# A change to a kernel

A Trainium2 kernel in raw Bass for eight cores. Each change is traced through the code before it is run; then its result is given, and at the end why.

## The inputs

From the reference program:

~~~python
kernel_name = 'mk_conv_seq_d2_conv_nchw256_258f44'
~~~

The reference program's inputs, by name, type and shape, before any split over the cores:

~~~text
x: float32 [4, 256, 64, 64]
L0_conv_theta_w: float32 [128, 256]
L0_conv_theta_b: float32 [128]
L0_conv_phi_w: float32 [128, 256]
L0_conv_phi_b: float32 [128]
L0_conv_g_w: float32 [128, 256]
L0_conv_g_b: float32 [128]
L0_conv_w_w: float32 [256, 128]
L0_conv_w_b: float32 [256]
L0_conv_gamma: float32 [256]
L0_conv_beta: float32 [256]
L1_conv_theta_w: float32 [32, 256]
L1_conv_theta_b: float32 [32]
L1_conv_phi_w: float32 [32, 256]
L1_conv_phi_b: float32 [32]
L1_conv_g_w: float32 [128, 256]
L1_conv_g_b: float32 [128]
L1_conv_out_w: float32 [256, 128]
L1_conv_out_b: float32 [256]
L1_conv_gamma: float32 [1]
~~~

## The kernel

This version passes the check below. Parts that the changes do not touch are left out, as marked.

~~~python
from contextlib import ExitStack
import concourse.bass as bass
from concourse import mybir
F32 = mybir.dt.float32
F32R = mybir.dt.float32r
ALU = mybir.AluOpType
ACT = mybir.ActivationFunctionType
AX = mybir.AxisListType
CORES = 8
P = 128
B, C, HW = 4, 256, 4096
W_IMG = 64
KT = C // P
CH = 512
NC = HW // CH
NP = B * NC
TL = CH // P
J = HW // 4
JC = J // P
NT = NC * B // CORES
D = C // 8
DV = C // 2
W1 = 2 * D + DV
PCH = CH // 4
NS = NT * TL
NE = NT * TL
AHEAD = 7
EARLY = 6
LAG = 2
PRING = 4
FILL = {0: 2, 1: 3, 2: 3}
SLOTS = 2
BN_EPS = 1e-5
EXP_LN_SET = 6
XRING = 8
XTR = 6
X_LOADS = {20: 0, 22: 1, 24: 2, 26: 3, 27: 4, 28: 5, 30: 6, 31: 7}
X_SPLITS = {19: (0,), 21: (1,), 23: (2,), 27: (3,), 29: (4,), 30: (5,), 31: (6, 7)}
EARLY_CONSTS_FROM, LATE_CONSTS_FROM = 6, 16
HALVED = 3
WARM = 2
WARM_COLUMNS = 448
FIRST_STAGE, STAGE_STEP = 1, 1
LEAD = 2
OWN_Y_EARLY = {30: 0, 31: 1}
LATE_SPLITS = 24
GPRING = 4
PROJECTED = "ttttttttgggggggg"
PROJECTIONS = [("tp" if kind == "t" else "g", PROJECTED[:i].count(kind)) for i, kind in enumerate(PROJECTED)]
WEIGHT_X_STEP = PROJECTIONS[PROJECTIONS.index(("tp", NC - 1)) + 1]
BANKS_P = 4
def shift_step(m):
    return TL * m + TL + 1 - AHEAD
def shift_of(s):
    return next((m for m in range(1, NT) if shift_step(m) == s), None)
W_GH, W_GL = 0, KT * DV
W_TA = W_GL + KT * DV
W_SET = W_TA + KT * P
XW = 2 * C + 2
SYMW = C + 2
GRAM_A, GRAM_B, GRAM_C = 0, 1, 2
S_VAR, S_RT, S_S, S_H, S_CW, S_D, S_FB, S_GB, S_BT, S_BG, S_RG, S_V, S_EPS, S_W = \
    0, 2, 4, 6, 8, 12, 14, 16, 18, 19, 20, 22, 24, 26
V_WB, V_GAM, V_BETA, V_BO, V_BTP, V_BG, V_G, V_BP, V_W = 0, 2, 4, 6, 8, 9, 10, 11, 12
SYM, TEE, KAY, ZEE, COV, STAGES = 0, 1, 2, 3, 4, 5
DVE_RESULTS = STAGES - 1
SIGNS = (1.0, 1.0, 1.0, -1.0, 1.0, -1.0 / B)
NX = len(SIGNS)
U_W = 2 * B + 1
COV_W = U_W + DV
ALL_W = COV_W + U_W + 2
def nonlocal_then_attention(nc, xT_in, x, wpT, wgtT, wtb, wwT, ww, w1T, woT, bgB, cols, eye, out):
    with ExitStack() as ctx:
        def sb(name, shape, dt=F32):
            return ctx.enter_context(nc.sbuf_tensor(name, shape, dt))
        def sem(name):
            return ctx.enter_context(nc.semaphore(name))
        with nc.sbuf_tensor("xl", [P, NC, 2, KT, CH], F32) as xl_t:
            pass
        with (nc.sbuf_tensor("expT", [P, PRING, 2, CH], F32) as expT,
              nc.sbuf_tensor("pT", [P, PRING, 2, 2, CH], F32R) as pT):
# ... lines 82 to 85 left out
        ident = sb("ident", [P, P])
# ... lines 87 to 91 left out
        wo_s, bgB_s = sb("wo", [P, C]), sb("bgB", [P, DV])
        r_s = sb("r", [P, KT, DV + NX])
        s1 = sb("s1", [P, 2, KT, SYMW])
        hl = sb("hl", [P, 2, KT, SYMW])
        e_s, t1_s = sb("e", [P, KT, C]), sb("t1", [P, KT, DV])
        gb_s, k_s = sb("gb", [P, DV]), sb("k", [P, DV])
# ... lines 98 to 108 left out
        sw1_s, w32 = sb("sw1", [P, KT, W1]), sb("w32", [P, KT, W1])
        gwo = sb("gwo", [P, C])
        with (nc.sbuf_tensor("in_ring", [P, XRING, TL, C], F32) as xt_in,
              nc.sbuf_tensor("xT", [P, XTR, TL, XW], F32R) as xT_t):
# ... lines 113 to 125 left out
        psum = ctx.enter_context(nc.psum_tensor("psum", [P, 8, 512], F32))
        B_TP, B_STEP, B_O = 4, 4, 6
        def o_bank(t):
            return psum[:, B_O + t % 2]
        def slot(e):
            o = 2 * (e % SLOTS)
            return psum[:, o:o + 2]
        def shift_bank(m):
            return psum[:, B_STEP] if m == 0 else psum[:, B_STEP + 1]
# ... lines 135 to 137 left out
        consts, consts_late = sem("consts"), sem("consts_late")
# ... lines 139 to 142 left out
        mid_ev = sem("mid_ev")
        bias_row_mm, bias_row_out, theta_mm, theta_out = sem("bias_row_mm"), sem("bias_row_out"), sem("theta_mm"), sem("theta_out")
# ... lines 145 to 176 left out
        def chunk_in(n):
            return 16 * (n // XRING + (n % XRING >= HALVED))
        def split_through(n):
            return n + 1 + min(n + 1, HALVED)
        def half(h):
            return slice(h * TL // 2, (h + 1) * TL // 2)
        def xT_hi(n):
            return xT_t[:, n % XTR, :, 0:C]
        def xT_lo(n):
            return xT_t[:, n % XTR, :, C + 2:XW]
        def gram_bank(b, which):
            return psum[:, 2 + 3 * (b % 2) + which]
        def xs(p):
            return xs_t[:, p]
        def xl(p):
            return xl_t[:, p, 1]
        def smc(off, n=1, parts=P):
            return sm[0:parts, off:off + n]
        def wk(off, n):
            return wset[:, off:off + KT * n].rearrange("p (k n) -> p k n", k=KT)
        def bank(kind, p):
            return B_TP + PROJECTIONS.index((kind, p)) % BANKS_P
        def tp_bank(p):
            return bank("tp", p)
        def g_at(i):
            return PROJECTIONS[i][1] if 0 <= i < len(PROJECTIONS) and PROJECTIONS[i][0] == "g" else None
        def blocks_at(i):
            return [e for e in range(EARLY) if i == len(PROJECTIONS) - EARLY + e]
        def g_bank(p):
            return bank("g", p)
        def column_half(h):
            return slice(h * CH // 2, (h + 1) * CH // 2)
        def o_half(h):
            return psum[:, (B_O + (NT - 1) % 2, 2)[h], column_half(h)]
        def y_half(h, m):
            return psum[:, ((0, 1), (3, B_STEP))[h][m], column_half(h)]
        def pooled(ap):
            return ap.rearrange("p (r i c j) -> p r c i j", i=2, j=2, c=W_IMG // 2)
        def pool_grid(ap):
            return ap.rearrange("p (r c) -> p r c", c=W_IMG // 2)
        early_consts = ((vc[:], cols), (wpT_s[:], wpT), (wtb_s[:], wtb), (ident[:], eye), (wgtT_s[:], wgtT), (bgB_s[:], bgB))
        late_consts = ((wwT_s[:], wwT), (ww_s[:, :, 0:DV], ww), (w1T_s[:], w1T), (wo_s[:], woT))
        def stages_at(n):
            return [(b, stage) for b in range(B) for stage in range(STAGES) if NC * (b + 1) + FIRST_STAGE + STAGE_STEP * stage == n]
        def own_bank(t):
            return psum[:, (4, 2, 3, 5)[t]]
        covu_flat = covu[:].rearrange("p s c -> p (s c)")
        def u_at(b):
            return covu[:, :, 2 * b:2 * b + 3]
        block = ctx.enter_context(nc.Block())
        @block.sync
        def _(sp):
            for n in range(NP):
# ... lines 230 to 237 left out
                if 0 <= n - EARLY_CONSTS_FROM < len(early_consts):
                    sp.dma_start(*early_consts[n - EARLY_CONSTS_FROM]).then_inc(consts, 16)
                if 0 <= n - LATE_CONSTS_FROM < len(late_consts):
                    sp.dma_start(*late_consts[n - LATE_CONSTS_FROM]).then_inc(consts_late, 16)
                if n in X_LOADS:
                    p = X_LOADS[n]
                    sp.dma_start(xl(p), x_v[:, :, p * CH:(p + 1) * CH]).then_inc(xst[p], 16)
            for m in range(NT):
                sp.wait_ge(th_hi, m + 1)
                sp.dma_start(theta4[2 * D:3 * D, m].bitcast(F32), theta4[0:D, m].bitcast(F32)).then_inc(th4[m], 16)
            def load_xadd(t):
                sp.dma_start(xadd[:, t % 2], x_v[:, :, t * CH:(t + 1) * CH]).then_inc(xadd_in[t % 2], 16)
# ... lines 250 to 264 left out
        def _(pool):
            nc.gpsimd.memset(xT_t[:, :, :, C:C + 2].bitcast(F32), 1.0).then_inc(ones_set, 1)
            nc.gpsimd.memset(e_s[:], 1.0).then_inc(warm_set, 1)
            nc.gpsimd.memset(smc(S_EPS), BN_EPS)
            for i, sign in enumerate(SIGNS):
# ... lines 270 to 272 left out
            pool.wait_ge(signs_set, 1)
            pool.wait_ge(consts, 16 * len(early_consts))
            nc.gpsimd.tensor_copy(z_s[:, DV + NX:DV + NX + 1], wtb_s[:, C:C + 1])
            nc.gpsimd.tensor_scalar(theta_bias[:], theta_bias[:], wtb_s[:, C:C + 1], None, ALU.mult).then_inc(biases_set, 1)
            pool.wait_ge(biases_set, 1)
            for b in range(B):
                pool.wait_ge(s_theta_out, b + 1)
                nc.gpsimd.tensor_tensor(z_s[:, DV:DV + NX], st_s[:, DV:DV + NX], theta_bias[:], ALU.add).then_inc(z_cols, 1)
            pool.wait_ge(gram_mm, NP)
            pool.wait_ge(tr_lo, split_through(NP - 1))
            pool.wait_ge(z_cols, B)
            nc.gpsimd.memset(phi4[3 * D:3 * D + 2].bitcast(F32), 1.0).then_inc(one_rows, 1)
            pool.wait_ge(one_rows, 1)
            def keys_out(p):
                part = slice(p * PCH, (p + 1) * PCH)
                pool.wait_ge(phi_hi, p + 1)
                nc.gpsimd.tensor_scalar(phi4[0:D, part], phib[D:2 * D, p % 2], 1.0, 1.0, ALU.mult, ALU.mult).then_inc(phi_two, 1)
                pool.wait_ge(phi_two, p + 1)
                nc.gpsimd.tensor_tensor(phi4[2 * D:3 * D, part], phib[D:2 * D, p % 2], phi4[D:2 * D, part], ALU.subtract).then_inc(phi_lo, 1)
                pool.wait_ge(phi_lo, p + 1)
            for p in range(NC):
                keys_out(p)
            def probs_hi(s):
                pool.wait_ge(ex2, 2 * (s + 1))
                if s >= PRING:
                    pool.wait_ge(pv_mm, s - PRING + 1)
                nc.gpsimd.tensor_scalar(pT[:, s % PRING, 0], expT[:, s % PRING], 1.0, 1.0, ALU.mult, ALU.mult).then_inc(pt_hi, 1)
            for s in range(NS):
                probs_hi(s)
        @block.scalar
        def _(act):
            def gram_out(b):
                act.wait_ge(gram_mm, NC * (b + 1))
                if b >= 2:
                    act.wait_ge(mid_ev, DVE_RESULTS * (b - 2) + 1)
                for m in range(KT):
                    ins = nc.scalar.activation(hl[:, b % 2, m], gram_bank(b, (GRAM_A, GRAM_B)[m])[:, 0:SYMW], ACT.Copy, scale=1.0 / HW)
                ins.then_inc(gram_hl, 1)
            def image_out(b, stage):
                if stage == SYM:
                    act.wait_ge(bias_row_mm, b + 1)
                    nc.scalar.copy(gb_s[:], psum[:, 1, C:C + P]).then_inc(bias_row_out, 1)
                elif stage == TEE:
                    act.wait_ge(theta_mm, b + 1)
                    nc.scalar.copy(r_s[:, :, 0:DV], psum[:, 0, 0:C].rearrange("p (k n) -> p k n", k=KT)).then_inc(theta_out, 1)
                elif stage == KAY:
                    act.wait_ge(s_theta_mm, b + 1)
                    if b >= 1:
                        act.wait_ge(z_cols, b)
                    nc.scalar.copy(st_s[:], psum[:, 0, C:C + P + NX]).then_inc(s_theta_out, 1)
                elif stage == ZEE:
                    act.wait_ge(mid_mm, STAGES * b + ZEE + 1)
                    nc.scalar.copy(z_s[:, 0:DV], psum[:, 1, 0:DV]).then_inc(z_out, 1)
            def own_v_out():
                act.wait_ge(own_mm, 1)
                nc.scalar.copy(vt_hi[:], psum[:, 1, 0:C].rearrange("p (k n) -> p k n", k=KT)).then_inc(vt_high, 1)
                nc.scalar.copy(v_s[:], psum[:, 1, C:2 * C]).then_inc(own_ev, 1)
            def own_a_out():
                act.wait_ge(own_mm, 2)
                nc.scalar.copy(a_s[:], psum[:, 1].rearrange("p (k n) -> p k n", k=KT)).then_inc(own_ev, 1)
            def own_y_hi(t):
                act.wait_ge(vx_mm, t + 1)
                nc.scalar.copy(y_t[:, t, 0], own_bank(t)).then_inc(vx_hi, 1)
            def split_hi(p):
                act.wait_ge(xst[p], 16)
                nc.scalar.copy(xs(p)[:, 0], xl(p)).then_inc(xs_hi, 1)
            for n in range(NP):
                if n < HALVED:
                    for h in range(2):
                        act.wait_ge(xin_first[n][h], 16)
                        nc.scalar.copy(xT_hi(n)[:, half(h)], xt_in[:, n, half(h)]).then_inc(tr_hi, 1)
                    continue
                act.wait_ge(xin[n % XRING], chunk_in(n))
                if n >= XTR:
                    act.wait_ge(gram_mm, n - XTR + 1)
                nc.scalar.copy(xT_hi(n), xt_in[:, n % XRING]).then_inc(tr_hi, 1)
                if n % NC == FIRST_STAGE and n > NC:
                    gram_out(n // NC - 1)
                for b, stage in stages_at(n - LEAD):
                    image_out(b, stage)
                    if (b, stage) == (0, COV):
                        own_v_out()
                    if (b, stage) == (1, COV):
                        own_a_out()
                if n == LATE_SPLITS:
                    act.wait_ge(consts_late, 16 * len(late_consts))
                    nc.scalar.copy(w1_parts[:, :, 0:2 * D], w1T_s[:, :, DV:W1]).then_inc(w1_hi, 1)
                for p in X_SPLITS.get(n, ()):
                    split_hi(p)
            own_y_hi(0)
            gram_out(B - 1)
            own_y_hi(1)
            image_out(B - 1, SYM)
            own_y_hi(2)
            image_out(B - 1, TEE)
            own_y_hi(3)
            image_out(B - 1, KAY)
# ... lines 370 to 373 left out
            act.wait_ge(wy_mm, 1)
            nc.scalar.copy(wy_parts[:, 0:2 * D], psum[:, 1, 448:448 + 2 * D]).then_inc(wy_hi, 1)
            def weight_tp_hi():
                act.wait_ge(w_sum, 1)
                nc.scalar.copy(wk(W_TA, P)[:, :, 0:2 * D], w32[:, :, DV:W1]).then_inc(w_hi, 1)
            def weight_g_hi():
                act.wait_ge(w_sum, 2)
                nc.scalar.copy(wk(W_GH, DV), w32[:, :, 0:DV]).then_inc(w_hi, 1)
            def scaled_w():
                for m in range(KT):
                    ins = nc.scalar.activation(sww_s[:, m], ww_s[:, m, 0:DV], ACT.Copy, scale=smc(S_S + m))
                ins.then_inc(sww_ready, 1)
            def theta_hi(p):
                act.wait_ge(th_mm, p + 1)
                if p == 0:
                    act.wait_ge(bias_ev, 1)
                nc.scalar.activation(theta4[0:D, p], psum[0:D, tp_bank(p)], ACT.Identity, bias=smc(S_BT, 1, D)).then_inc(th_hi, 1)
            def phi_hi_out(p):
                act.wait_ge(phi_pool, p + 1)
                if p >= 2:
                    act.wait_ge(phi_lo, p - 1)
                for place in (phib[D:2 * D, p % 2], phi4[D:2 * D, p * PCH:(p + 1) * PCH]):
                    ins = nc.scalar.activation(place, phip[D:2 * D, p % 2], ACT.Identity, bias=sm[D:2 * D, S_BT:S_BT + 1])
                ins.then_inc(phi_hi, 1)
            def bias_g(p):
                act.wait_ge(g_raw, p + 1)
                if p == 0:
                    act.wait_ge(bias_ev, 2)
                if p >= GPRING:
                    act.wait_ge(gt_mm, p - GPRING + 1)
                nc.scalar.activation(gpool[:, p % GPRING], graw[:, p % 2], ACT.Identity, bias=smc(S_BG)).then_inc(g_bias, 1)
            def turned_g_hi(p):
                act.wait_ge(gt_mm, p + 1)
                nc.scalar.copy(gT[:, 0, p], psum[:, g_bank(p), 0:P]).then_inc(gt_hi, 1)
            def exponent1(e):
                m, r = divmod(e, TL)
                act.wait_ge(mx, e + 1)
                if r == 0 and m >= 2:
                    act.wait_ge(ln_done, m - 1)
                nc.scalar.activation(slot(e), slot(e), ACT.Exp, bias=nmax[:, m % 2, r:r + 1],
                                     accum_out=den[:, m % 2, r:r + 1]).then_inc(ex1, 1)
                if r == TL - 1:
                    act.wait_ge(ex1, e + 1)
                    if m >= 1:
                        act.wait_ge(sh_all, m)
                    nc.scalar.activation(lnden[:], den[:, m % 2], ACT.Ln).then_inc(ln_done, 1)
            def shift_row(m):
                act.wait_ge(sh_mm, m + 1)
                nc.scalar.copy(theta4[3 * D:3 * D + 2, m], shift_bank(m)[0:2]).then_inc(sh_row, 1)
            def exponent2(s):
                if s >= PRING:
                    act.wait_ge(pt_lo, s - PRING + 1)
                for jj in range(2):
                    act.wait_ge(e2_mm, 2 * s + jj + 1)
                    nc.scalar.activation(expT[:, s % PRING, jj], psum[:, B_STEP + jj], ACT.Exp).then_inc(ex2, 1)
            def attn_hi(t):
                act.wait_ge(pv_mm, TL * (t + 1))
                if t >= 1:
                    act.wait_ge(y_mm, KT * t)
                nc.scalar.copy(oh[:], o_bank(t)).then_inc(o_hi, 1)
            def attn_hi_last():
                act.wait_ge(y_mm, KT * (NT - 1))
                for h in range(2):
                    act.wait_ge(pv_mm, NS + h)
                    nc.scalar.copy(oh[:, column_half(h)], o_half(h)).then_inc(o_hi, 1)
            def weight_x_hi():
                act.wait_ge(wx_mm, 1)
                nc.scalar.copy(wxh[:], psum[:, 2, 0:C]).then_inc(wx_hi, 1)
            for i, (kind, p) in enumerate(PROJECTIONS):
                for e in blocks_at(i - 1):
# ... lines 444 to 464 left out
            for e in range(EARLY - 1, AHEAD - 1):
                exponent1(e)
            for s in range(NS + LAG + 1):
                t, q = divmod(s - LAG, TL)
                if q == 0 and 1 <= t < NT:
                    attn_hi(t - 1)
                if q == 0 and t == NT:
                    attn_hi_last()
                if s < NS:
                    exponent2(s)
                if s + AHEAD - 1 < NE:
                    exponent1(s + AHEAD - 1)
                if shift_of(s) is not None:
                    shift_row(shift_of(s))
        @block.tensor
        def _(pe):
            def split_product(o, wh, wl, vh, vl, start, stop):
                nc.tensor.matmul(o, wh, vh, start=start, stop=False)
                nc.tensor.matmul(o, wl, vh, start=False, stop=False)
                return nc.tensor.matmul(o, wh, vl, start=False, stop=stop)
            def gram(n):
                b, c = divmod(n, NC)
                if n >= HALVED:
                    pe.wait_ge(tr_lo, split_through(n))
                elif n == 0:
                    pe.wait_ge(ones_set, 1)
                if c == 0 and b >= 2:
                    pe.wait_ge(gram_ev, b - 1)
                for t in range(TL):
                    if n < HALVED and t % (TL // 2) == 0:
                        pe.wait_ge(tr_lo, 2 * n + t // (TL // 2) + 1)
                    first, last = c == 0 and t == 0, c == NC - 1 and t == TL - 1
                    own = xT_t[:, n % XTR, t]
                    low = own[:, C + 2:XW]
                    nc.tensor.matmul(gram_bank(b, GRAM_C)[:, 0:SYMW], own[:, 0:P], own[:, 0:SYMW], start=first, stop=last)
                    nc.tensor.matmul(gram_bank(b, GRAM_A)[:, 0:SYMW], low[:, 0:P], own[:, 0:SYMW], start=first, stop=False)
                    nc.tensor.matmul(gram_bank(b, GRAM_B)[:, 0:SYMW], low[:, P:2 * P], own[:, 0:SYMW], start=first, stop=last)
                    ins = nc.tensor.matmul(gram_bank(b, GRAM_A)[:, SYMW:SYMW + P + 2], own[:, P:2 * P], own[:, P:SYMW], start=False, stop=last)
                ins.then_inc(gram_mm, 1)
            def image_product(b, stage):
                if stage == SYM:
                    pe.wait_ge(gram_hl, b + 1)
                    if b == 0:
                        pe.wait_ge(consts, 16 * len(early_consts))
                    if b >= 1:
                        pe.wait_ge(mid_ev, DVE_RESULTS * b)
                    for m, k in ((0, 0), (0, 1), (1, 1)):
                        nc.tensor.transpose(psum[:, 0, m * C + k * P:m * C + (k + 1) * P], hl[:, b % 2, k, m * P:(m + 1) * P], ident[:])
                    pe.wait_ge(gram_ev, b + 1)
                    nc.tensor.transpose(psum[:, 0, C:C + P], s1[:, b % 2, 0, P:2 * P], ident[:]).then_inc(mid_mm, 1)
                    if b == 1:
                        pe.wait_ge(vt_parts, 1)
                    if 1 <= b <= 2:
                        pe.wait_ge(own_ev, b)
                    for k in range(KT):
                        nc.tensor.matmul(psum[:, 1, C:C + P], s1[:, b % 2, k, C:C + 1].to_broadcast([P, P]), wgtT_s[:, k, 0:DV],
                                         start=(k == 0), stop=False)
                    nc.tensor.matmul(psum[:, 1, C:C + P], ident[:], bgB_s[:], start=False, stop=True).then_inc(bias_row_mm, 1)
                elif stage == TEE:
                    pe.wait_ge(bias_row_out, b + 1)
                    pe.wait_ge(mid_ev, DVE_RESULTS * b + 1)
                    for m in range(KT):
                        for k in range(KT):
                            ins = nc.tensor.matmul(psum[:, 1, m * P:(m + 1) * P], e_s[:, k, m * P:(m + 1) * P], wgtT_s[:, k, 0:DV],
                                                   start=(k == 0), stop=(k == KT - 1))
                    ins.then_inc(mid_mm, 1)
                    for m in range(KT):
                        for k in range(KT):
                            ins = nc.tensor.matmul(psum[:, 0, m * P:(m + 1) * P], e_s[:, k, m * P:(m + 1) * P], wgtT_s[:, k, DV:C],
                                                   start=(k == 0), stop=(k == KT - 1))
                    ins.then_inc(theta_mm, 1)
                elif stage == KAY:
                    pe.wait_ge(mid_ev, DVE_RESULTS * b + 2)
                    for k in range(KT):
                        ins = nc.tensor.matmul(psum[:, 1, 3 * P:4 * P], wpT_s[:, k], t1_s[:, k], start=(k == 0), stop=(k == KT - 1))
                    ins.then_inc(mid_mm, 1)
                    pe.wait_ge(theta_out, b + 1)
                    for k in range(KT):
                        ins = nc.tensor.matmul(psum[:, 0, C:C + P + NX], wgtT_s[:, k, DV:C], r_s[:, k], start=(k == 0), stop=(k == KT - 1))
                    ins.then_inc(s_theta_mm, 1)
                elif stage == ZEE:
                    pe.wait_ge(s_theta_out, b + 1)
                    pe.wait_ge(mid_ev, DVE_RESULTS * b + 3)
                    nc.tensor.matmul(psum[:, 1, 0:P], st_s[:, 0:DV], k_s[:], start=True, stop=True).then_inc(mid_mm, 1)
                else:
                    pe.wait_ge(z_cols, b + 1)
                    pe.wait_ge(z_out, b + 1)
                    if b == 0:
                        pe.wait_ge(biases_set, 1)
                    nc.tensor.matmul(psum[:, 0, 0:P + NX + 1], k_s[:], z_s[:], start=True, stop=True).then_inc(mid_mm, 1)
            def own_v():
                for m in range(KT):
                    nc.tensor.matmul(psum[:, 1, m * P:(m + 1) * P], wtb_s[:, m * P:(m + 1) * P], k_s[:], start=True, stop=True)
                nc.tensor.matmul(psum[:, 1, C:2 * C], k_s[:], wtb_s[:, 0:C], start=True, stop=True).then_inc(own_mm, 1)
            def own_a():
                pe.wait_ge(consts_late, 16 * len(late_consts))
                for m in range(KT):
                    ins = nc.tensor.matmul(psum[:, 1, m * C:(m + 1) * C], wwT_s[:, m * P:(m + 1) * P], v_s[:], start=True, stop=True)
                ins.then_inc(own_mm, 1)
            def own_y(t):
                pe.wait_ge(xs_lo, t + 1)
                pe.wait_ge(vt_parts, 1)
                for k in range(KT):
                    ins = split_product(own_bank(t), vt_hi[:, k], vt_lo[:, k], xs(t)[:, 0, k], xs(t)[:, 1, k], k == 0, k == KT - 1)
                ins.then_inc(vx_mm, 1)
            pe.wait_ge(warm_set, 1)
            for _ in range(WARM):
                nc.tensor.matmul(psum[:, 0, 0:WARM_COLUMNS], e_s[:, 0, 0:P], e_s[:].rearrange("p k n -> p (k n)")[:, 0:WARM_COLUMNS],
                                 start=True, stop=True)
            for n in range(NP):
                gram(n)
# ... lines 576 to 583 left out
            def project_first(p, k):
                if p == 0 and k == 0:
                    pe.wait_ge(w1_lo, 1)
                if p <= 1 and k == 0:
                    pe.wait_ge(vx_lo, 1 if p == 0 else NT)
                w = w1_parts[:, k]
                split_product(psum[0:2 * D, tp_bank(p)], w[:, 0:2 * D], w[:, 2 * D:4 * D], xs(p)[:, 0, k], xs(p)[:, 1, k], k == 0, False)
            first_parts = iter([(p, k) for p in range(NT) for k in range(KT)])
            image_product(B - 1, SYM)
            own_y(2)
            image_product(B - 1, TEE)
            own_y(3)
            image_product(B - 1, KAY)
# ... lines 597 to 600 left out
            project_first(*next(first_parts))
            pe.wait_ge(mid_ev, DVE_RESULTS * B)
            for m in range(KT):
                ins = nc.tensor.matmul(psum[:, 0, m * C:m * C + ALL_W], wwT_s[:, m * P:(m + 1) * P], covu_flat[:, 0:ALL_W],
                                       start=True, stop=True)
            ins.then_inc(var_mm, 1)
            for part in first_parts:
                project_first(*part)
            def weight_product(at, cols):
                for m in range(KT):
                    for k in range(KT):
                        ins = nc.tensor.matmul(psum[:, at, m * W1 + cols.start:m * W1 + cols.stop], a_s[:, k, m * P:(m + 1) * P],
                                               sw1_s[:, k, cols], start=(k == 0), stop=(k == KT - 1))
                ins.then_inc(w_mm, 1)
            pe.wait_ge(sw_ready, 1)
            pe.wait_ge(variance, 1)
            for k in range(KT):
                ins = nc.tensor.matmul(psum[:, 1, 448:448 + 2 * D], ww_s[:, k, 0:DV], sw1_s[:, k, DV:W1], start=(k == 0), stop=(k == KT - 1))
            ins.then_inc(wy_mm, 1)
            pe.wait_ge(sw_ready, 2)
            weight_product(2, slice(DV, W1))
            pe.wait_ge(d_ready, 1)
            for k in range(KT):
                ins = nc.tensor.matmul(psum[0:2 * D, 0, 500:501], w1T_s[:, k, DV:W1], smc(S_D + k), start=(k == 0), stop=(k == KT - 1))
            ins.then_inc(bias_mm, 1)
            def bias_g_product():
                for k in range(KT):
                    ins = nc.tensor.matmul(psum[:, 1, P:P + 1], w1T_s[:, k, 0:DV], smc(S_D + k), start=(k == 0), stop=(k == KT - 1))
                ins.then_inc(bias_mm, 1)
            def project_second(p):
                if p == 0:
                    pe.wait_ge(wy_lo, 1)
                split_product(psum[0:2 * D, tp_bank(p)], wy_parts[:, 0:2 * D], wy_parts[:, 2 * D:4 * D], y_t[:, p, 0], y_t[:, p, 1],
                              False, True).then_inc(th_mm, 1)
            def project_theta(p):
                pe.wait_ge(xs_lo, p + 1)
                if p == NT:
                    pe.wait_ge(w_lo, 1)
                x_p = xs(p)
                for k in range(KT):
                    w = wk(W_TA, P)[:, k]
                    ins = split_product(psum[0:2 * D, tp_bank(p)], w[:, 0:2 * D], w[:, 2 * D:4 * D], x_p[:, 0, k], x_p[:, 1, k],
                                        k == 0, k == KT - 1)
                ins.then_inc(th_mm, 1)
            def project_g(p):
                if p == 0:
                    pe.wait_ge(w_lo, 2)
                pe.wait_ge(xs_lo, p + 1)
                x_p = xs(p)
                for k in range(KT):
                    ins = split_product(psum[:, g_bank(p)], wk(W_GH, DV)[:, k], wk(W_GL, DV)[:, k], x_p[:, 0, k], x_p[:, 1, k],
                                        k == 0, k == KT - 1)
                ins.then_inc(g_mm, 1)
            def turn_g(p):
                pe.wait_ge(g_bias, p + 1)
                nc.tensor.transpose(psum[:, g_bank(p), 0:P], gpool[:, p % GPRING], ident[:]).then_inc(gt_mm, 1)
            def weight_x_product():
                pe.wait_ge(sww_ready, 1)
                for k in range(KT):
                    ins = nc.tensor.transpose(psum[:, 2, k * P:(k + 1) * P], sww_s[:, k], ident[:])
                ins.then_inc(wx_mm, 1)
            def energies1(e):
                m, r = divmod(e, TL)
                if r == 0:
                    pe.wait_ge(th4[m], 16)
                if e == 0:
                    pe.wait_ge(th_lo, NT)
                    pe.wait_ge(phi_lo, NC)
                    pe.wait_ge(wx_lo, 1)
                    pe.wait_ge(bias_ev, 2)
                if e >= SLOTS:
                    pe.wait_ge(ex1, e - SLOTS + 1)
                for h in range(2):
                    ins = nc.tensor.matmul(slot(e)[:, h], theta4[0:3 * D, m, r * P:(r + 1) * P],
                                           phi4[0:3 * D, h * CH:(h + 1) * CH], start=True, stop=True)
                ins.then_inc(e1_mm, 1)
            def turn_shift(m):
                pe.wait_ge(sh_two, m + 1)
                if m == 0:
                    pe.wait_ge(gt_lo, PROJECTIONS[-BANKS_P][1] + 1)
                else:
                    pe.wait_ge(ex2, 2 * (shift_step(m) + 1))
                for r in range(TL):
                    ins = nc.tensor.transpose(shift_bank(m)[0:2, r * P:(r + 1) * P], shift2[:, r], ident[:])
                ins.then_inc(sh_mm, 1)
            def energies2(s):
# ... lines 687 to 692 left out
                for jj in range(2):
                    if s >= 1:
                        pe.wait_ge(ex2, 2 * (s - 1) + jj + 1)
                    if jj == 1 and s >= 1 and shift_of(s - 1) is not None:
                        pe.wait_ge(sh_row, shift_of(s - 1) + 1)
                    nc.tensor.matmul(psum[:, B_STEP + jj], phi4[0:3 * D + 2, (2 * q + jj) * P:(2 * q + jj + 1) * P],
                                     theta4[0:3 * D + 2, t], start=True, stop=True).then_inc(e2_mm, 1)
            def attend(s):
                t, q = divmod(s, TL)
                pe.wait_ge(pt_lo, s + 1)
                if q == 0:
                    if t >= 2:
                        pe.wait_ge(y_ev, KT * (t - 1))
                    elif t == 0:
                        pe.wait_ge(gt_lo, NC)
                if t == NT - 1:
                    attend_last(s, q)
                    return
                for jj in range(2):
                    ins = split_product(o_bank(t), gT[:, 0, 2 * q + jj], gT[:, 1, 2 * q + jj],
                                        pT[:, s % PRING, 0, jj], pT[:, s % PRING, 1, jj],
                                        q == 0 and jj == 0, q == TL - 1 and jj == 1)
                ins.then_inc(pv_mm, 1)
            def attend_last(s, q):
                if q == 0:
                    pe.wait_ge(ex1, NE)
                    pe.wait_ge(sh_row, NT)
                for h in range(2):
                    for jj in range(2):
                        ins = split_product(o_half(h), gT[:, 0, 2 * q + jj], gT[:, 1, 2 * q + jj],
                                            pT[:, s % PRING, 0, jj, column_half(h)], pT[:, s % PRING, 1, jj, column_half(h)],
                                            q == 0 and jj == 0, q == TL - 1 and jj == 1)
                    if h == 1 or q == TL - 1:
                        ins.then_inc(pv_mm, 1)
            def x1_last(h, m):
                if (h, m) == (0, 0):
                    pe.wait_ge(ex1, NE)
                    pe.wait_ge(sh_row, NT)
                if (h, m) == (1, 1):
                    pe.wait_ge(ex2, 2 * NS)
                part, cols = slice(m * P, (m + 1) * P), column_half(h)
                split_product(y_half(h, m), wxh[:, part], wxl[:, part], y_t[:, NT - 1, 0, cols], y_t[:, NT - 1, 1, cols], True, False)
            def convolve(t, m):
                if m == 0:
                    pe.wait_ge(o_lo, t + 1)
                else:
                    pe.wait_ge(y_ev, KT * t + m)
                if t == 0 and m == 0:
                    pe.wait_ge(wx_lo, 1)
                    pe.wait_ge(wo_done, 1)
                part = slice(m * P, (m + 1) * P)
                split_product(o_bank(t), wxh[:, part], wxl[:, part], y_t[:, t, 0], y_t[:, t, 1], True, False)
                split_product(o_bank(t), woh[:, part], wol[:, part], oh[:], ol[:], False, True).then_inc(y_mm, 1)
            def convolve_last(h):
                pe.wait_ge(o_lo, NT + h)
                cols = column_half(h)
                for m in range(KT):
                    split_product(y_half(h, m), woh[:, m * P:(m + 1) * P], wol[:, m * P:(m + 1) * P], oh[:, cols], ol[:, cols],
                                  False, True).then_inc(y_mm, 1)
            for i, (kind, p) in enumerate(PROJECTIONS):
                if i >= BANKS_P:
# ... lines 754 to 756 left out
                        pe.wait_ge(th_lo, min(b + 1, NT))
                    else:
                        pe.wait_ge(gt_lo, b + 1)
                if kind == "g":
                    project_g(p)
                elif p < NT:
                    project_second(p)
                else:
                    project_theta(p)
                if (kind, p) == ("tp", 1):
                    bias_g_product()
                    weight_product(3, slice(0, DV))
                if (kind, p) == ("tp", NC - 1):
                    weight_x_product()
                if g_at(i - 2) is not None:
                    turn_g(g_at(i - 2))
                if (kind, p) == PROJECTIONS[-1]:
                    turn_shift(0)
                for e in blocks_at(i):
                    energies1(e)
            turn_g(NC - 2)
            turn_g(NC - 1)
            for e in range(EARLY, AHEAD):
                energies1(e)
            for s in range(NS + LAG + 2):
                t, q = divmod(s - LAG, TL)
                if s < NS:
                    energies2(s)
                if s == 0:
                    pe.wait_ge(gt_lo, NC)
                    pe.wait_ge(wo_done, 1)
                for _ in range(FILL.get(s, 0)):
                    nc.tensor.matmul(o_bank(1), woh[:, 0:P], y_t[:, 0, 0], start=True, stop=True)
                if s + AHEAD < NE:
                    energies1(s + AHEAD)
                if s == NS - 2:
                    for h, m in ((0, 0), (0, 1), (1, 0)):
                        x1_last(h, m)
                if LAG <= s < NS + LAG:
                    attend(s - LAG)
                if s == NS + LAG - 1:
                    x1_last(1, 1)
                if shift_of(s) is not None:
                    turn_shift(shift_of(s))
                if q == 0 and 1 <= t < NT:
                    convolve(t - 1, 0)
                if q == 2 and 1 <= t < NT:
                    convolve(t - 1, 1)
                if q == 0 and t == NT:
                    for h in range(2):
                        convolve_last(h)
        @block.vector
        def _(dve):
            tt, ts, stt, cp = nc.vector.tensor_tensor, nc.vector.tensor_scalar, nc.vector.scalar_tensor_tensor, nc.vector.tensor_copy
            steps = [0]
            def then(ins):
                steps[0] += 1
                ins.then_inc(chain, 1)
                dve.wait_ge(chain, steps[0])
            def gram_sum(b):
                dve.wait_ge(gram_hl, b + 1)
                s, low = s1[:, b % 2], hl[:, b % 2]
                stt(s[:, 0], gram_bank(b, GRAM_C)[:, 0:SYMW], 1.0 / HW, low[:, 0], ALU.mult, ALU.add)
                stt(s[:, 1, P:SYMW], gram_bank(b, GRAM_A)[:, SYMW:SYMW + P + 2], 1.0 / HW, low[:, 1, P:SYMW], ALU.mult, ALU.add)
                cp(s[:, 1, 0:P], low[:, 1, 0:P]).then_inc(gram_ev, 1)
                if b == 0:
                    dve.wait_ge(signs_set, 1)
                dve.wait_ge(gram_ev, b + 1)
                for k in range(KT):
                    ts(r_s[:, k, DV:DV + NX], signs[:], s[:, k, C:C + 1], None, ALU.mult)
            def image_result(b, stage):
                if stage == ZEE:
                    return
                dve.wait_ge(mid_mm, STAGES * b + stage + 1)
                mean = s1[:, b % 2, :, C:C + 1]
                if stage == SYM:
                    ins = tt(e_s[:], psum[:, 0].rearrange("p (k n) -> p k n", k=KT), s1[:, b % 2, :, 0:C], ALU.add)
                elif stage == TEE:
                    for m in range(KT):
                        ins = stt(t1_s[:, m], bgB_s[:], mean[:, m], psum[:, 1, m * P:(m + 1) * P], ALU.mult, ALU.add)
                elif stage == KAY:
                    dve.wait_ge(bias_row_out, b + 1)
                    ins = stt(k_s[:], gb_s[:], vc[:, V_BP:V_BP + 1], psum[:, 1, 3 * P:4 * P], ALU.mult, ALU.add)
                else:
                    columns = psum[:, 0, P:P + NX].rearrange("p (s c) -> p s c", s=2)
                    if b == 0:
                        cp(covu[:, 1, U_W:U_W + 2], psum[:, 0, P + 1:P + NX + 1:NX - 1])
                        then(tt(u_at(0), columns, offs[:], ALU.add))
                        ins = cp(covu[:, 0, U_W:COV_W], psum[:, 0, 0:P])
                    else:
                        tt(u_at(b), columns, offs[:], ALU.add).then_inc(chain, 1)
                        steps[0] += 1
                        ins = tt(covu[:, 0, U_W:COV_W], psum[:, 0, 0:P], covu[:, 0, U_W:COV_W], ALU.add)
                ins.then_inc(mid_ev, 1)
                if stage == COV and b == 0:
                    ts(minus_own[:], covu[:, :, 2], -1.0, None, ALU.mult)
                    then(ts(offs[:, :, 1:3], covu[:, :, 1:3], -1.0, None, ALU.mult))
                    then(nc.vector.memset(covu[:, :, 1], 0.0))
                elif stage == COV and b < B - 1:
                    dve.wait_ge(chain, steps[0])
                    then(tt(offs[:, :, 2], covu[:, :, 2 * b + 2], minus_own[:], ALU.add))
            def own_v_lo():
                dve.wait_ge(vt_high, 1)
                dve.wait_ge(own_ev, 1)
                tt(vt_lo[:], psum[:, 1, 0:C].rearrange("p (k n) -> p k n", k=KT), vt_hi[:], ALU.subtract).then_inc(vt_parts, 1)
            def split_x(p):
                dve.wait_ge(xs_hi, p + 1)
                tt(xs(p)[:, 1], xl(p), xs(p)[:, 0], ALU.subtract).then_inc(xs_lo, 1)
            for n in range(NP):
                b, c = divmod(n, NC)
                if n < HALVED:
                    for h in range(2):
                        dve.wait_ge(tr_hi, 2 * n + h + 1)
                        tt(xT_lo(n)[:, half(h)], xt_in[:, n, half(h)], xT_hi(n)[:, half(h)], ALU.subtract).then_inc(tr_lo, 1)
                    continue
                dve.wait_ge(tr_hi, split_through(n))
                tt(xT_lo(n), xt_in[:, n % XRING], xT_hi(n), ALU.subtract).then_inc(tr_lo, 1)
                if b >= 1 and c == FIRST_STAGE:
                    gram_sum(b - 1)
                for done, stage in stages_at(n - LEAD):
                    image_result(done, stage)
                    if (done, stage) == (0, COV):
                        own_v_lo()
                if n == LATE_SPLITS:
                    dve.wait_ge(consts_late, 16 * len(late_consts))
                    then(ts(gwo[:], wo_s[:], vc[:, V_G:V_G + 1], None, ALU.mult))
                    then(cp(woh[:], gwo[:]))
                    tt(wol[:], gwo[:], woh[:], ALU.subtract).then_inc(wo_done, 1)
                    dve.wait_ge(w1_hi, 1)
                    tt(w1_parts[:, :, 2 * D:4 * D], w1T_s[:, :, DV:W1], w1_parts[:, :, 0:2 * D], ALU.subtract).then_inc(w1_lo, 1)
                for p in X_SPLITS.get(n, ()):
                    split_x(p)
            def own_y_lo(t):
                dve.wait_ge(vx_hi, t + 1)
                tt(y_t[:, t, 1], own_bank(t), y_t[:, t, 0], ALU.subtract).then_inc(vx_lo, 1)
            own_y_lo(0)
            gram_sum(B - 1)
# ... lines 894 to 926 left out
            dve.wait_ge(wy_hi, 1)
            tt(wy_parts[:, 2 * D:4 * D], psum[:, 1, 448:448 + 2 * D], wy_parts[:, 0:2 * D], ALU.subtract).then_inc(wy_lo, 1)
            then(tt(smc(S_D, KT), smc(S_D, KT), smc(S_S, KT), ALU.mult))
            tt(smc(S_D, KT), smc(S_D, KT), vc[:, V_BETA:V_BETA + KT], ALU.add).then_inc(d_ready, 1)
            dve.wait_ge(bias_mm, 1)
            ts(smc(S_BT, 1, 2 * D), psum[0:2 * D, 0, 500:501], vc[0:2 * D, V_BTP:V_BTP + 1], None, ALU.add).then_inc(bias_ev, 1)
            def weight_sum(i, cols):
                dve.wait_ge(w_mm, i + 1)
                o = psum[:, 2 + i, 0:KT * W1].rearrange("p (k n) -> p k n", k=KT)
                tt(w32[:, :, cols], o[:, :, cols], w1T_s[:, :, cols], ALU.add).then_inc(w_sum, 1)
            def weight_tp_lo():
                dve.wait_ge(w_hi, 1)
                tt(wk(W_TA, P)[:, :, 2 * D:4 * D], w32[:, :, DV:W1], wk(W_TA, P)[:, :, 0:2 * D], ALU.subtract).then_inc(w_lo, 1)
            def weight_g_lo():
                dve.wait_ge(w_hi, 2)
                tt(wk(W_GL, DV), w32[:, :, 0:DV], wk(W_GH, DV), ALU.subtract).then_inc(w_lo, 1)
                dve.wait_ge(bias_mm, 2)
                ts(smc(S_BG), psum[:, 1, P:P + 1], vc[:, V_BG:V_BG + 1], None, ALU.add).then_inc(bias_ev, 1)
            def output_bias():
                then(ts(smc(S_GB, KT), vc[:, V_BO:V_BO + KT], vc[:, V_G:V_G + 1], None, ALU.mult))
                tt(smc(S_FB, KT), smc(S_D, KT), smc(S_GB, KT), ALU.add)
            def weight_x_lo():
                dve.wait_ge(wx_hi, 1)
                tt(wxl[:], psum[:, 2, 0:C], wxh[:], ALU.subtract).then_inc(wx_lo, 1)
            def y_out(t, m):
                dve.wait_ge(y_mm, KT * t + m + 1)
                dve.wait_ge(xadd_in[t % 2], 16 * (t // 2 + 1))
                if t >= 1:
                    dve.wait_ge(stored[m], 16 * t)
                stt(ostage[:, m], o_bank(t), smc(S_FB + m), xadd[:, t % 2, m], ALU.add, ALU.add).then_inc(y_ev, 1)
            def y_out_last(h):
                cols = column_half(h)
                for m in range(KT):
                    dve.wait_ge(y_mm, KT * (NT - 1) + KT * h + m + 1)
                    if h == 0:
                        dve.wait_ge(xadd_in[(NT - 1) % 2], 16 * ((NT - 1) // 2 + 1))
                        dve.wait_ge(stored[m], 16 * (NT - 1))
                    stt(ostage[:, m, cols], y_half(h, m), smc(S_FB + m), xadd[:, (NT - 1) % 2, m, cols], ALU.add, ALU.add).then_inc(y_ev, 1)
            def theta_lo(p):
                dve.wait_ge(th_hi, p + 1)
                stt(theta4[D:2 * D, p], psum[0:D, tp_bank(p)], smc(S_BT, 1, D), theta4[0:D, p], ALU.add, ALU.subtract).then_inc(th_lo, 1)
            def pool_phi(p):
                dve.wait_ge(th_mm, p + 1)
                if p >= 2:
                    dve.wait_ge(phi_hi, p - 1)
                nc.vector.tensor_reduce(pool_grid(phip[D:2 * D, p % 2]), pooled(psum[D:2 * D, tp_bank(p)]), AX.XY, ALU.max).then_inc(phi_pool, 1)
            def pool_g(p):
                dve.wait_ge(g_mm, p + 1)
                if p >= 2:
                    dve.wait_ge(g_bias, p - 1)
                nc.vector.tensor_reduce(pool_grid(graw[:, p % 2]), pooled(psum[:, g_bank(p)]), AX.XY, ALU.max).then_inc(g_raw, 1)
            def split_g(p):
                dve.wait_ge(gt_hi, p + 1)
                tt(gT[:, 1, p], psum[:, g_bank(p), 0:P], gT[:, 0, p], ALU.subtract).then_inc(gt_lo, 1)
            def row_max(e):
                m, r = divmod(e, TL)
                dve.wait_ge(e1_mm, e + 1)
                if m >= 2 and r == 0:
                    dve.wait_ge(ex1, TL * (m - 1))
                    dve.wait_ge(sh_all, m - 1)
                nc.vector.tensor_reduce(nmax[:, m % 2, r:r + 1], slot(e), AX.XY, ALU.max, negate=True).then_inc(mx, 1)
            def make_shift(m):
                dve.wait_ge(ln_done, m + 1)
                tt(shift[:], nmax[:, m % 2], lnden[:], ALU.subtract).then_inc(sh_all, 1)
                dve.wait_ge(sh_all, m + 1)
                cp(shift_r[:], shift[:]).then_inc(sh_hi, 1)
                dve.wait_ge(sh_hi, m + 1)
                if m >= 1:
                    dve.wait_ge(sh_mm, m)
                cp(shift2[:, :, 0], shift_r[:])
                tt(shift2[:, :, 1], shift[:], shift_r[:], ALU.subtract).then_inc(sh_two, 1)
            def probs_lo(s):
                dve.wait_ge(pt_hi, s + 1)
                tt(pT[:, s % PRING, 1], expT[:, s % PRING], pT[:, s % PRING, 0], ALU.subtract).then_inc(pt_lo, 1)
            def attn_lo(t):
                dve.wait_ge(o_hi, t + 1)
                tt(ol[:], o_bank(t), oh[:], ALU.subtract).then_inc(o_lo, 1)
            def attn_lo_last():
                for h in range(2):
                    dve.wait_ge(o_hi, NT + h)
                    cols = column_half(h)
                    tt(ol[:, cols], o_half(h), oh[:, cols], ALU.subtract).then_inc(o_lo, 1)
            for i, (kind, p) in enumerate(PROJECTIONS):
                if (kind, p) == PROJECTIONS[-1]:
# ... lines 1011 to 1053 left out
def kernel(**inputs):
# ... lines 1055 to 1057 left out
    def a(name):
        return np.asarray(inputs[name])
    def tiles(w):
        return np.ascontiguousarray(w.reshape(KT, P, -1).transpose(1, 0, 2))
    def col(v):
        return tiles(v.reshape(-1, 1)).reshape(P, KT) if v.size == C else v.reshape(-1, 1)
# ... lines 1064 to 1095 left out
    args = [nc.dram_tensor("in_" + n, v.shape, mybir.dt.from_np(v.dtype), kind="ExternalInput").ap() for n, v in maps[0].items()]
    out = nc.dram_tensor("out_y", (C, HW // halves), F32, kind="ExternalOutput").ap()
# ... lines 1098 to 1102 left out
~~~

## The check

Each version is built for the chip and then run in the instruction-level simulator with its race detector on. The run must end, and the outputs must be finite and agree with the reference within bounds. A version can fail by a data race, a semaphore race, a deadlock, NaN or inf, wrong values, a read of memory that it has not written, or a refusal by the build. The simulator fills memory that was never written with NaN and refuses most reads of bytes that still belong to an earlier tile. The race detector takes semaphore waits and drains, with what follows from them, as order. Queue order serves between TensorE's matmuls and transposes, except in the row-tile case below; on another engine it does not order a compute instruction's write after an earlier compute instruction's read, whatever the distance. It also counts as data races, when nothing orders them, two engines on one PSUM bank and 32-partition quadrant, reads included; two matmuls from different row tiles of one tiling mode into one bank and quadrant; and two Pool instructions in which different Q7 cores both read or both write the same 16 partitions, the cores being counted from each operand's start partition. A wait on an engine's compute instruction covers its earlier compute instructions. Most reads of SBUF or PSUM bytes last written under another tensor's name are refused, padding included.

## Change 1, to the kernel above

~~~diff
--- before.py
+++ after.py
@@ -638,9 +638,8 @@
                     pe.wait_ge(w_lo, 1)
                 x_p = xs(p)
                 for k in range(KT):
-                    w = wk(W_TA, P)[:, k]
-                    ins = split_product(psum[0:2 * D, tp_bank(p)], w[:, 0:2 * D], w[:, 2 * D:4 * D], x_p[:, 0, k], x_p[:, 1, k],
-                                        k == 0, k == KT - 1)
+                    for j in range(4):
+                        ins = nc.tensor.matmul(psum[32 * j:32 * j + 32, tp_bank(p)], w32[:, k, W1 - D:W1], xl(p)[:, k], start=k == 0, stop=k == KT - 1)
                 ins.then_inc(th_mm, 1)
             def project_g(p):
                 if p == 0:
~~~

### Trace

1. The diff has one hunk, in `project_theta`, which runs for p = 4..7. The three-part split product on `wk(W_TA, P)` and `xs(p)` goes. In its place come eight plain matmuls per p: k = 0..1, j = 0..3, stationary `w32[:, k, W1 - D:W1]`, moving `xl(p)[:, k]`, output `psum[32 * j:32 * j + 32, tp_bank(p)]`. The waits on `xs_lo` and `w_lo` and the `th_mm` increment stay.

2. Which columns and rows? D = 256 // 8 = 32, DV = 128, W1 = 192, so the weight slice is 160:192. `weight_tp_hi` copies `w32[:, :, DV:W1]` (128:192) to columns 0:64 of W_TA, so rows 32..63 of the old product came from 160:192. The printed reader is `pooled(psum[D:2 * D, tp_bank(p)])`, partitions 32..63, which is j = 1. The other three copies fill quadrants 0, 2 and 3. `theta4` has NT = 4 blocks, so the theta rows of p ≥ 4 have no visible consumer. The row mapping is sound.

3. Are the operands and array tiles legal? K = 128 partitions, M = 32, N = 512 fp32, one bank exactly. Output starts are 0, 32, 64 and 96. The Trainium skill's TensorE page makes the output's start partition the column tile and lists those four starts. All four tiles use every row, so they are column tiles and not different row tiles. Both inputs are declared F32. This closes as legal.

4. Do the start flags clash? For k = 0 each j starts its own quadrant, and for k = 1 each accumulates. The skill's PSUM page limits a start's clearing to the bank and the quadrants written, so j = 1 does not clear j = 0. The groups stay apart.

5. Are the banks free? PROJECTIONS index 4 gives bank 4, index 7 gives bank 7. The printed wait there is `pe.wait_ge(th_lo, min(b + 1, NT))`; lines 754 to 756 are left out. The new quadrants 2 and 3 of banks 4 and 5 were earlier read as `own_bank(0)` and `own_bank(3)`; `project_first` waits `vx_lo` at 1 and then NT, which follows those reads. No conflict shows.

6. Is `w32` ready? At p = 4, `pe.wait_ge(w_lo, 1)` follows `weight_tp_lo`, which waits `w_hi` 1, which waits `w_sum` 1, incremented by the write of `w32[:, :, cols]` for the theta and phi columns. Those bytes are written under that name, and later p are covered by queue order.

7. What does `xl(p)` hold at that moment? `xl(p)` is `xl_t[:, p, 1]`, and `xl_t` is opened by `with nc.sbuf_tensor("xl", [P, NC, 2, KT, CH], F32) as xl_t:` whose body is `pass`. The allocation is therefore returned at once and later tensors take its place: 8·2·2·512·4 = 64 KiB per partition. The declaration of `xs_t` is in the left-out lines.

8. Does `xs_t` lie on it? `xl_t` has a dimension of 2 of which only index 1 is ever used, while `xs(p)` is indexed `[:, 0, k]` and `[:, 1, k]`, the same [NC, 2, KT, CH] form. That layout makes sense only if the load lands where the low half will go, with `tt(xs(p)[:, 1], xl(p), xs(p)[:, 0], ALU.subtract)` working in place. The placement is inferred, not printed. A separate 64 KiB for each would leave the unused index 0 and the immediate release without purpose.

9. Trace p = 4. The sync queue loads `xl(4)` at n = 27 under the name xl. The scalar engine copies it to `xs(4)[:, 0]` at n = 29. The vector engine then writes `xs(4)[:, 1]` over the loaded bytes, under the name xs, and increments `xs_lo`. `project_theta(4)` waits `xs_lo` ≥ 5, so its read certainly comes after that overwrite. The matmul then reads through `xl` bytes last written through `xs`. Chunks 5..7 go the same way.

10. Could it be a race instead? `pe.wait_ge(xs_lo, p + 1)` orders the read after the write, so the order is fixed and the read is of the wrong tenant. If the name check let it through, phi would be computed from the tiny low remainders of x and the values would be far off, but that comes later.

11. Forecast: row mapping, tiles, banks and weights hold. The read of `xl(p)` after the in-place split is met first, on every schedule, as a read of memory that belongs to another tensor. Wrong values rank second.

Verdict before the run: it reads memory that it has not written, or goes out of bounds (chance of passing: 4 in 100).

### Result

The version read memory that it had not written, or went out of bounds.

~~~text
RuntimeError: Attempt to read data for sbuf tensor xl (id: 6) accessed memory that's potentially conflicting with
  - xs (line 75, 
~~~

## Trying a fix

Steps 8 and 9 found it: the message, cut after "line 75,", names xl (id: 6) conflicting with xs. `project_theta` must take x from xs, whose halves sum to x; both survive. Bitcast to F32, each feeds its own `w32` matmul, keeping the four copies.

~~~diff
--- before.py
+++ after.py
@@ -640,5 +640,7 @@
                 for k in range(KT):
                     for j in range(4):
-                        ins = nc.tensor.matmul(psum[32 * j:32 * j + 32, tp_bank(p)], w32[:, k, W1 - D:W1], xl(p)[:, k], start=k == 0, stop=k == KT - 1)
+                        for v in range(2):
+                            ins = nc.tensor.matmul(psum[32 * j:32 * j + 32, tp_bank(p)], w32[:, k, W1 - D:W1], x_p[:, v, k].bitcast(F32),
+                                                   start=k == 0 and v == 0, stop=k == KT - 1 and v == 1)
                 ins.then_inc(th_mm, 1)
             def project_g(p):
~~~

No read through xl remains after the in-place split, and `xs_lo` at p + 1 covers both halves of xs. Sixteen matmuls per p still give one `th_mm` increment, each quadrant starting once. The remaining risks are the F32 view of xs as a moving operand, and an unprinted reader of the theta rows or of banks 4 to 7. Both look small, since `theta4` is bitcast likewise and quadrant 1 holds the phi rows. Chance of passing: 85 in 100.

The patched version passed the check.

The run confirms that `xs(p)` through a bitcast is readable there and that the outputs agree within bounds; it does not prove that the halves sum exactly to x, and the patched version was not run on a chip. The patch cures the fault with no new wait. It gives up the single unsplit read of x: sixteen matmuls per p in place of eight. The four copies and the whole `w32` slice stay.

## Why change 1 failed

The deciding rule is the check's: most reads of bytes last written under another tensor's name are refused, this matmul's among them, even where a wait orders the read after the write. Before the change these lines took both operands from `x_p = xs(p)` and `wk(W_TA, P)`, under the names that wrote them.

A chip (not run) has no such check. If `xs(p)[:, 1]` lies exactly on `xl(p)`, as the in-place layout suggests, the matmul would multiply the small remainders in place of x, and phi would be wrong.

The trace in hindsight. Step 9 decided it, and its order holds. The recounts hold: weight columns 160:192, 64 KiB for `xl_t`, `xl(4)` loaded at n = 27 and split at n = 29. Steps 7 and 8 rested on the left-out declaration of `xs_t` and marked the overlap as inferred; the message settles that xs and xl overlap, though not the exact offset. Step 5 rested on left-out wait lines and said so. Step 10's wrong values, ranked second, were not reached by the failing run; the patched version no longer reads `xl` there.

To carry over. When an edit moves a read to another tensor name in raw Bass, check whether that tensor was released and its bytes rewritten, in place or otherwise, under another name before the read.
